# A change to a kernel

A Trainium2 kernel in raw Bass. Each change is traced through the code before it is run; then its result is given, and at the end why.

## The inputs

From the reference program:

~~~python
kernel_name = 'mk_flamingo_gated_d2_seqx_r4_8d3de0'
~~~

The reference program's inputs, by name, type and shape:

~~~text
x: float32 [16, 256, 256]
ctx_1024: float32 [16, 256, 256]
g_xattn: float32 [2]
g_ffn: float32 [2]
L0_xattn_Wq: float32 [256, 256]
L0_xattn_Wk: float32 [256, 256]
L0_xattn_Wv: float32 [256, 256]
L0_ffn_gate_w: float32 [32, 256]
L0_ffn_e_bias: float32 [32]
L0_ffn_up_w: float32 [32, 128, 256]
L0_ffn_down_w: float32 [32, 256, 128]
L0_ffn_shared_up_w: float32 [512, 256]
L0_ffn_shared_down_w: float32 [256, 512]
L1_xattn_wq: float32 [256, 256]
L1_xattn_bq: float32 [256]
L1_xattn_wk: float32 [256, 256]
L1_xattn_bk: float32 [256]
L1_xattn_wv: float32 [256, 256]
L1_xattn_bv: float32 [256]
L1_xattn_wo: float32 [256, 256]
L1_xattn_bo: float32 [256]
L1_ffn_W_fc: float32 [1024, 256]
L1_ffn_W_proj: float32 [256, 1024]
~~~

## The kernel

This version passes the check below. Parts that the changes do not touch are left out, as marked.

~~~python
from contextlib import ExitStack
import numpy as np
import concourse.bass as bass
from concourse import mybir
F32 = mybir.dt.float32
F16 = mybir.dt.float16
ALU = mybir.AluOpType
ACT = mybir.ActivationFunctionType
AX_X = mybir.AxisListType.X
P = 128
NB, SEQ, D = 16, 256, 256
DT = D // P
PAIR = 2
T = PAIR * SEQ
TT = T // P
GROUPS = NB // PAIR
EXPERTS, SHARED = 32, 4
CHUNKS = EXPERTS + SHARED
FC = 8
TOP_GROUPS, TOP_K = 4, 6
EXPERT_GROUPS = 8
ROUTED_SCALE = 2.5
HEADS, HD = 16, 16
STEPS, BETA, THRESHOLD = 5, 0.9, 1.0
EPS = 1e-5
SX = 16.0
SW = 256.0
SR = 8.0
SV = 16.0
SM = 16.0
SF = 1.0 / 16.0
BIG = 1.0e30
WEIGHTS = {}
def pack(part, sizes):
    at = 0
    for name, n in sizes:
        WEIGHTS[name] = (part, at, n)
        at += n
    return at
STAGES = 3
# ... lines 41 to 44 left out
ROUNDS = (7, 2)
STAGE = tuple(-(-c // (r * STAGES)) for c, r in zip(_cols, ROUNDS))
WCOLS = tuple(n * r * STAGES for n, r in zip(STAGE, ROUNDS))
CONSTS = {}
CCOLS = 0
# ... lines 50 to 53 left out
HEAD = 4
class Signal:
    def __init__(self, sem, events):
        self.sem = sem
        self.events = list(events)
    def at(self, g, event):
        return HEAD + g * len(self.events) + self.events.index(event) + 1
def wait(eng, sem, value):
    if not isinstance(value, int) or value > 0:
        eng.wait_ge(sem, value)
class Banks:
    def __init__(self, banks, full, read, steps):
        self.banks, self.full, self.read, self.steps = banks, full, read, list(steps)
    def bank(self, step):
        return self.banks[self.steps.index(step) % len(self.banks)]
    def reader(self, step):
        return self.read[self.steps.index(step) % len(self.banks)]
    def full_at(self, g, step):
        return g * len(self.steps) + self.steps.index(step) + 1
    def read_at(self, g, step, done=1):
        k, n = self.steps.index(step), len(self.banks)
        return HEAD + g * len(range(k % n, len(self.steps), n)) + k // n + done
    def wait_free(self, eng, g, step):
        wait(eng, self.reader(step), self.read_at(g, step, 0))
    def wait_full(self, eng, g, step):
        eng.wait_ge(self.full, self.full_at(g, step))
    def wait_read(self, eng, g, step):
        eng.wait_ge(self.reader(step), self.read_at(g, step))
def constants():
    c = np.zeros((P, CCOLS), np.float32)
    def put(name, a):
        o, n = CONSTS[name]
        c[:a.shape[0], o:o + n] = a.reshape(a.shape[0], n)
# ... lines 87 to 108 left out
def build(nc, x, ctx, gates, weights0, weights1, consts, ebias, bqk, bv, bo, x_mid, den_mid, out):
    with ExitStack() as whole:
        sem = lambda name: whole.enter_context(nc.semaphore(name))
        psum = [whole.enter_context(nc.psum_tensor(f"bank{b}", [P, 512], F32)) for b in range(8)]
        def sb(name, shape, dt=F32, to=whole):
            return to.enter_context(nc.sbuf_tensor(name, shape, dt))
# ... lines 115 to 125 left out
        def const(name):
            o, n = CONSTS[name]
            return table[:, o:o + n]
# ... lines 129 to 132 left out
        def weight(part, name, start, n):
            layer, at, _ = WEIGHTS[name]
            return part[layer][:, at + start:at + start + n]
# ... lines 136 to 164 left out
            def _(act):
                act.wait_ge(consts_in, 6 * 16)
                nc.scalar.activation(tanh_g[:, :], gate_in[:, :], ACT.Tanh).then_inc(tanh_done, 1)
                for k, _, before, rounds in packs:
                    n = STAGE[k]
                    with act.Fori(0, rounds) as i:
                        for s in range(STAGES):
                            act.wait_ge(loaded[s], (i + before) * 16 + 16)
                            nc.scalar.activation(w_hi[k][:, bass.ds(i * (STAGES * n) + s * n, n)], stage[:, s, 0:n],
                                                 ACT.Copy, scale=SW).then_inc(rounded, 1)
# ... lines 175 to 192 left out
        def parts3(a_hi, a_lo, b_hi, b_lo):
            return ((a_hi, b_hi), (a_hi, b_lo), (a_lo, b_hi))
        def product(pe, dst, pairs):
            todo = [ab for a_hi, a_lo, b_hi, b_lo in pairs for ab in parts3(a_hi, a_lo, b_hi, b_lo)]
            for n, (a, b) in enumerate(todo):
                mm = pe.matmul(dst, a, b, start=n == 0, stop=n == len(todo) - 1)
            return mm
        def run(main, *sides):
            never = 1000
            slots = [next(side, never) for side in sides]
            def until(now):
                for n, side in enumerate(sides):
                    while slots[n] <= now:
                        slots[n] = next(side, never)
            for now, _ in enumerate(main):
                until(now)
            until(never - 1)
        def transposes(pe, bank, src, dt):
            for tt in range(TT):
                mm = pe.transpose(bank[:, tt * P:(tt + 1) * P], src[:, tt, dt * P:(dt + 1) * P], ident)
            return mm
        with ExitStack() as first:
# ... lines 215 to 254 left out
            FILL = {"ctx0": 0, "ctx1": 0, "k0": 2, "k1": 3, "v0": 4, "v1": 5, "x0": 7, "x1": 7, "q0": 9, "q1": 10,
# ... lines 256 to 279 left out
            def previous(sig, g, k):
                return HEAD + g * len(sig.events) + k + 1
            block = first.enter_context(nc.Block())
            def attend_sp(sp, i, j):
                p = j
                wait(sp, x_out[p], 16 * i)
                sp.dma_start(x_tok[p][:, :, :], x[2 * i + j]).then_inc(x_in[p], 16)
                g = 2 * i + j
                if not isinstance(g, int) or g > 0:
                    ring.wait_full(sp, g - 1, "ctx1")
                sp.dma_start(ctx_tok[:, :, :], ctx[2 * i + j]).then_inc(ctx_in, 16)
            def attend_pe(pe, i, j):
                p, g = j, 2 * i + j
                def fill(step):
                    ring.wait_free(pe, g, step)
                    return ring.bank(step)
                def project(s, a_hi, a_lo, src):
                    for m in range(2):
                        yield FILL[f"{s}{m}"]
                        b = fill(f"{s}{m}")
                        for dt in range(DT):
                            ring.wait_read(pe, g, f"{src}{dt}")
                        product(pe, b[:, :], [(weight(w_hi, f"w{s}0", dt * D + m * P, P),
                                               weight(w_lo, f"w{s}0", dt * D + m * P, P),
                                               a_hi[:, dt, :], a_lo[:, dt, :]) for dt in range(DT)]) \
                            .then_inc(ring.full, 1)
# ... lines 306 to 374 left out
                def high(step, hi, scale):
                    yield FILL[step]
                    ring.wait_full(act, g, step)
                    nc.scalar.activation(hi, ring.bank(step)[:, :], ACT.Copy, scale=scale).then_inc(hi_done.sem, 1)
                def high_turned(s):
                    act.wait_ge(turned.sem, turned.at(g, s))
                    nc.scalar.activation(rot_hi[s][:, :, :], rot[s][:, 0:2, :], ACT.Copy).then_inc(hi_done.sem, 1)
# ... lines 382 to 405 left out
            def moments_of(dve, sig, src):
                for tt in range(TT):
                    nc.vector.bn_stats(stats[:, tt, :], src[:, tt, :])
                dve.drain()
                for tt in range(TT):
                    nc.vector.bn_aggr(moments[:, tt, :], stats[:, tt, :])
                dve.drain()
                nc.vector.tensor_scalar(var_eps[:, :], moments[:, :, 1], EPS, None, ALU.add).then_inc(sig.sem, 1)
            def normalise(dve, sig, k, rs, g, src):
                dve.wait_ge(rs.sem, rs.at(g, f"{k}"))
                for tt in range(TT):
                    ins = nc.vector.tensor_scalar(xn[:, tt, :], src[:, tt, :], moments[:, tt, 0:1], rstd[:, tt:tt + 1],
                                                  ALU.subtract, ALU.mult)
                ins.then_inc(sig.sem, 1)
            def low_of_bank(dve, rg, sig, g, step, key, hi, lo, scale, cols=slice(None), rows=slice(None)):
                dve.wait_ge(sig.sem, sig.at(g, key))
                nc.vector.scalar_tensor_tensor(out=lo, in0=rg.bank(step)[rows, cols], scalar=scale, in1=hi,
                                               op0=ALU.mult, op1=ALU.subtract).then_inc(rg.reader(step), 1)
            def attend_dve(dve, i, j):
                p, g = j, 2 * i + j
                def low(step, hi, lo, scale):
                    yield FILL[step]
                    low_of_bank(dve, ring, hi_done, g, step, step, hi, lo, scale)
                def turn(s):
                    cos = const(f"c{s}").unsqueeze(1).to_broadcast([P, PAIR, SEQ])
                    sin = const(f"s{s}").unsqueeze(1).to_broadcast([P, PAIR, SEQ])
                    for m, (fa, fb) in enumerate(((cos, sin), (sin, cos))):
                        yield FILL[f"{s}{m}"]
                        ring.wait_full(dve, g, f"{s}{m}")
                        src = ring.bank(f"{s}{m}")[:, :].rearrange("p (b t) -> p b t", b=PAIR)
                        for n, f in enumerate((fa, fb)):
                            ins = nc.vector.tensor_tensor(
                                rot[s][:, 2 * m + n, :].rearrange("p (b t) -> p b t", b=PAIR), src, f, ALU.mult)
                        ins.then_inc(ring.reader(f"{s}{m}"), 1)
                def values(n):
                    yield from low(f"v{n}", v_hi[:, 2 * n:2 * n + 2, :].rearrange("p t d -> p (t d)"),
                                   v_lo[:, 2 * n:2 * n + 2, :].rearrange("p t d -> p (t d)"), SV / (SX * SW))
# ... lines 443 to 491 left out
            def low_of_turned(dve, g, s):
                dve.wait_ge(hi_done.sem, hi_done.at(g, s))
                nc.vector.tensor_tensor(rot_lo[s][:, :, :], rot[s][:, 0:2, :], rot_hi[s][:, :, :], ALU.subtract) \
                  .then_inc(lo_done.sem, 1)
            def router(dve, g):
                V = nc.vector
                def done(ins):
                    dve.drain()
# ... lines 500 to 545 left out
            def attend_pool(pool, i, j):
                g = 2 * i + j
                def power(k):
                    pool.wait_ge(norm.sem, norm.at(g, f"var{k}"))
                    nc.gpsimd.tensor_tensor(rstd[:, :], var_eps[:, :], minus_half[:, :], ALU.pow) \
                      .then_inc(rsqrt.sem, 1)
                def turn(s):
                    for m in range(2):
                        ring.wait_read(pool, g, f"{s}{m}")
                    nc.gpsimd.tensor_tensor(rot[s][:, 0, :], rot[s][:, 0, :], rot[s][:, 2, :], ALU.subtract)
                    nc.gpsimd.tensor_tensor(rot[s][:, 1, :], rot[s][:, 1, :], rot[s][:, 3, :], ALU.add) \
                      .then_inc(turned.sem, 1)
# ... lines 558 to 561 left out
                yield FILL["q1"] + 1
                turn("q")
                yield FILL["o1"] + 1
                power(1)
            def experts_pe(pe, i, j):
                p, g = j, 2 * i + j
                def up(e):
                    wait(pe, relu_done.sem, previous(relu_done, g, e - 2))
                    product(pe, hbank[e % 2][:, :],
                            [(weight(w_hi, "up", (e * DT + dt) * P, P), weight(w_lo, "up", (e * DT + dt) * P, P),
                              xf_hi[p][:, dt, :], xf_lo[p][:, dt, :]) for dt in range(DT)]).then_inc(up_done.sem, 1)
                def spread(e):
                    wait(pe, gated_done.sem, previous(gated_done, g, e - 1))
                    pe.matmul(cbank[:, :], pick16[0:96, e:e + 1].to_broadcast([96, P]), comb_t[p][:, :],
                              start=True, stop=True).then_inc(cb_done.sem, 1)
                def down(e):
                    pe.wait_ge(hid_lo_done.sem, hid_lo_done.at(g, e))
                    if e == 0:
                        wait(pe, x_done.sem, previous(x_done, g, -1))
                    for tt in range(TT):
                        hi, lo = (h[:, e % 3, tt * P:(tt + 1) * P] for h in (hid_hi, hid_lo))
                        for n, (a, b) in enumerate(parts3(hi, lo, weight(w_hi, "down", e * D, D),
                                                          weight(w_lo, "down", e * D, D))):
                            mm = pe.matmul(acc[tt // 2][:, (tt % 2) * D:(tt % 2 + 1) * D], a, b,
                                           start=e == 0 and n == 0 and tt % 2 == 0,
                                           stop=e == CHUNKS - 1 and n == 2, skip_group_check=True)
                    mm.then_inc(down_done.sem, 1)
# ... lines 589 to 634 left out
            def experts_pool(pool, i, j):
                g = 2 * i + j
                for e in range(CHUNKS):
                    if e < EXPERTS:
                        pool.wait_ge(gated_done.sem, gated_done.at(g, e))
                    else:
                        pool.wait_ge(relu_done.sem, relu_done.at(g, e))
                    wait(pool, hid_lo_done.sem, previous(hid_lo_done, g, e - 3))
                    by = gated if e < EXPERTS else relu
                    nc.gpsimd.tensor_tensor(hid[:, e % 3, :], relu[:, e % 2, :], by[:, e % 2, :], ALU.mult) \
                      .then_inc(hid_done.sem, 1)
                    yield
            def experts_sp(sp, i, j):
                g = 2 * i + j
                sp.wait_ge(x_done.sem, x_done.at(g, 1))
                sp.dma_start(x_mid[g], x_tok[j][:, :, :]).then_inc(x_out[j], 16)
            def both(eng, attend, experts):
                for _ in attend(eng, 0, 0):
                    pass
                with eng.Fori(0, GROUPS // 2 - 1) as i:
                    for j in range(2):
                        run(experts(eng, i, j), attend(eng, i + j, 1 - j))
                last = GROUPS // 2 - 1
                run(experts(eng, last, 0), attend(eng, last, 1))
                run(experts(eng, last, 1), iter(()))
            @block.sync
            def _(sp):
                attend_sp(sp, 0, 0)
                attend_sp(sp, 0, 1)
                with sp.Fori(0, GROUPS // 2 - 1) as i:
                    for j in range(2):
                        experts_sp(sp, i, j)
                        attend_sp(sp, i + 1, j)
                for j in range(2):
                    experts_sp(sp, GROUPS // 2 - 1, j)
                for j in range(2):
                    sp.wait_ge(x_out[j], 16 * (GROUPS // 2))
            @block.tensor
            def _(pe):
                pe.wait_ge(preset, 1)
                both(pe, attend_pe, experts_pe)
            @block.scalar
            def _(act):
                both(act, attend_act, experts_act)
            @block.vector
            def _(dve):
                for p in range(2):
                    nc.vector.memset(comb_t[p][64:96, :], 0.0)
                nc.vector.memset(g_pad[:, :, EXPERT_GROUPS:], BIG)
                nc.vector.memset(e_pad[:, :, EXPERTS:], BIG).then_inc(preset, 1)
                dve.wait_ge(preset, 1)
                both(dve, attend_dve, experts_dve)
            @block.gpsimd
            def _(pool):
                for s in (norm, rsqrt, hi_done, lo_done, turned, combined, up_done, relu_done, cb_done, gated_done,
                          hid_done, hid_hi_done, hid_lo_done, down_done, x_done):
                    pool.sem_inc(s.sem, HEAD)
                for s in ring.read:
                    pool.sem_inc(s, HEAD)
                both(pool, attend_pool, experts_pool)
        layer0.close()
        with ExitStack() as second:
            x_tok = sb("x1_tok", [P, TT, D], to=second)
            x_res = [sb(f"x1_res{p}", [P, TT, D], to=second) for p in range(2)]
            ctx_tok = sb("ctx1_tok", [P, TT, D], to=second)
            xn = sb("xn1", [P, TT, D], to=second)
# ... lines 701 to 712 left out
            NPR = 4
# ... lines 714 to 720 left out
            proj = sb("proj", [P, 2, D], to=second)
            xf_hi, xf_lo = (sb(f"xf1_{n}", [P, DT, T], F16, second) for n in ("hi", "lo"))
            relu = sb("relu1", [P, 2, T], to=second)
            hid = sb("hid1", [P, 2, T], to=second)
            hid_hi, hid_lo = (sb(f"hid1_{n}", [P, 2, T], F16, second) for n in ("hi", "lo"))
            drive, leak, spike, spikes = (sb(n, [P, TT * D], to=second) for n in ("drive", "leak", "spike", "spikes"))
            mem = [sb(f"mem{k}", [P, TT * D], to=second) for k in range(2)]
            acc, ubank = psum[0:2], psum[2]
            heads = range(HEADS)
            ROW = HEADS + 4
            SLOTS = PAIR * ROW
            MAX = tuple(b * ROW for b in range(PAIR))
            TURN = tuple(b * ROW + HEADS for b in range(PAIR))
            MIX_LAG = 2
            firsts = Banks(psum[3:4], sem("b_first_full"), [sem("b_first_read")],
                           [s for b in range(PAIR) for s in (*(f"{b}max{h}" for h in heads), f"{b}turn")])
            seconds = Banks(psum[4:6], sem("b_second_full"), [sem(f"b_second_read{b}") for b in range(2)],
                            [f"{b}exp{h}" for b in range(PAIR) for h in heads])
            FRONT = {"ctx0": 3, "ctx1": 4, "k0": 6, "k1": 8, "x0": 11, "x1": 12, "q0": 14, "q1": 16,
                     "v0": 18, "v1": 20}
            front = Banks(psum[6:7], sem("b_front_full"), [sem("b_front_read")], list(FRONT))
            MIXED = tuple((b + 2) * ROW for b in range(PAIR))
            WO = (MIXED[1] + 1, MIXED[1] + 6)
            NORM, F_AT, UP_AT, UP_STEP, DOWN_LAG = WO[1] + 1, WO[1] + 5, WO[1] + 7, 4, 5
            DRIVE_AT = UP_AT + UP_STEP * (FC - 1) + DOWN_LAG + 1
            FIRE_STEP = 4
            def fire_slot(k, c):
                return DRIVE_AT + 1 + FIRE_STEP * (2 * (k - 2) + c) // 2
            FIRED_AT = DRIVE_AT + 1 + FIRE_STEP * STEPS
            tail = Banks(psum[7:8], sem("b_tail_full"), [sem("b_tail_read")],
                         ["wo0", "wo1", "f0", "f1"] + [f"up{f}" for f in range(FC)])
            TAIL_TURNS = FIRED_AT // SLOTS
            x_in, ctx_in, res_in, x_out = (sem(f"b_{n}") for n in ("x_in", "ctx_in", "res_in", "x_out"))
            norm = Signal(sem("b_norm"), ["var0", "xn0"])
            norm_f = Signal(sem("b_norm_f"), ["var0", "xn0"])
            rsqrt, rsqrt_f = Signal(sem("b_rsqrt"), ["0"]), Signal(sem("b_rsqrt_f"), ["0"])
            front_hi = Signal(sem("b_front_hi"), ["ctx0", "ctx1", "k0", "k1", "x0", "x1", "q0", "q1"])
            front_lo = Signal(sem("b_front_lo"), ["k0", "k1", "q0", "q1"])
            values = Signal(sem("b_values"), range(TT))
            stacked = [sem(f"b_stacked{b}") for b in range(PAIR)]
            STACKED = 6 * 16
            max_high = Signal(sem("b_max_high"), ["0max", "1max"])
            max_stacked = sem("b_max_stacked")
            mixing = Signal(sem("b_mixing"), [f"{b}head{h}" for b in range(PAIR) for h in heads])
# ... lines 765 to 767 left out
            att_done = Signal(sem("b_att_done"), range(PAIR))
            att_high = Signal(sem("b_att_high"), range(PAIR))
# ... lines 770 to 782 left out
            passed, pool_passed = sem("b_passed"), sem("b_pool_passed")
            heads_start = (norm, norm_f, rsqrt, rsqrt_f, front_hi, front_lo, values, max_high, mixing, mix_read,
                           inverted, att_done, att_high, att_low, x_mixed, tail_hi, hid_done, hid_hi_done,
                           hid_lo_done, down_done, driven, potential, over, counted, fired)
            block = second.enter_context(nc.Block())
            def exists(g, first=0):
                return not isinstance(g, int) or first <= g < GROUPS
            def groups(eng, front_of, attention_of, tail_of):
                def beside(g, p):
                    sides = [tail_of(eng, g - turn, (p + turn) % 2, turn)
                             for turn in range(TAIL_TURNS, 0, -1) if exists(g - turn)]
                    if exists(g + 1):
                        sides.append(front_of(eng, g + 1, 1 - p))
                    run(attention_of(eng, g, p), *sides)
# ... lines 797 to 802 left out
                for g in range(GROUPS - 1, GROUPS + TAIL_TURNS):
                    beside(g, g % 2)
            def in_turn(turn, steps):
                for slot, work, *args in sorted(steps, key=lambda s: s[0]):
                    if slot // SLOTS == turn:
                        yield slot % SLOTS
                        work(*args)
            def load(sp, g):
                sp.dma_start(ctx_tok[:, :, :], ctx[g]).then_inc(ctx_in, 16)
                sp.dma_start(x_tok[:, :, :], x_mid[g]).then_inc(x_in, 16)
            def stack(sp, g, p, b):
                for stack, first_tile, roles in ((k_stack, 0, (qk_hi, qk_hi, qk_lo)), (q_stack, 2, (qk_hi, qk_lo, qk_hi))):
                    for r, part in enumerate(roles):
                        sp.dma_start(stack[b][r * HD:(r + 1) * HD, :, :],
                                     part[p][:, first_tile:first_tile + 2, b * SEQ:(b + 1) * SEQ]).then_inc(stacked[b], 16)
            def stack_max(sp, g, b):
                firsts.wait_read(sp, g, f"{b}turn")
                sp.dma_start(q_stack[b][96:97, :, :], max_hi[:, :]).then_inc(max_stacked, 16)
                sp.dma_start(q_stack[b][97:98, :, :], max_lo[:, :]).then_inc(max_stacked, 16)
            def invert(sp, g, b):
                n = g * PAIR + b + 1
                sp.wait_ge(mix_read.sem, mix_read.at(g, f"{b}1"))
                sp.dma_start(den[:, :], mixed[HD:HD + 97:32, :, :]).then_inc(den_in, 16)
                sp.wait_ge(inverted.sem, inverted.at(g, b))
                sp.dma_start(den_mid[b].rearrange("c (r k) -> (c r) k", k=den.shape[1]), den_inv[:, :]).then_inc(den_saved, 16)
                sp.wait_ge(den_saved, 16 * n)
                for c in range(4):
                    sp.dma_start(inverse[32 * c:32 * c + 32, :, :].rearrange("p n q -> p (n q)"),
                                 den_mid[b, c].partition_broadcast(32)).then_inc(inverse_in, 16)
            @block.sync
            def _(sp):
                sp.wait_ge(preset, 1)
                load(sp, 0)
                def stacks(g, p, b):
                    sp.wait_ge(front_lo.sem, front_lo.at(g, "q1"))
                    if exists(g - 1):
                        sp.sem_inc(passed, 1)
                        seconds.wait_full(sp, g - 1, f"{b}exp{HEADS - 1}")
                    stack(sp, g, p, b)
                def beside(g, p):
                    if exists(g - 1):
                        stack_max(sp, g - 1, 0)
                    if exists(g - 2):
                        wait(sp, x_out, HEAD + 16 * (g - 3))
                        sp.dma_start(x_res[p][:, :, :], x_mid[g - 2]).then_inc(res_in, 16)
                    if exists(g + 1):
                        sp.wait_ge(norm.sem, norm.at(g, "xn0"))
                        sp.sem_inc(passed, 1)
                        front.wait_full(sp, g, "ctx1")
                        load(sp, g + 1)
                    if exists(g - 2):
                        invert(sp, g - 2, 1)
                    if exists(g):
                        stacks(g, p, 0)
                    if exists(g - 1):
                        stack_max(sp, g - 1, 1)
                        invert(sp, g - 1, 0)
                    if exists(g):
                        stacks(g, p, 1)
                    if exists(g - 3):
                        sp.wait_ge(fired.sem, fired.at(g - 3, 0))
                        sp.dma_start(out[g - 3], x_res[1 - p][:, :, :]).then_inc(x_out, 16)
                for g in range(TAIL_TURNS):
                    beside(g, g % 2)
# ... lines 867 to 872 left out
            def front_pe(pe, g, p):
                def fill(step):
                    front.wait_free(pe, g, step)
                    return front.bank(step)
                for dt in range(DT):
                    yield FRONT[f"ctx{dt}"]
                    if dt == 0:
                        pe.wait_ge(ctx_in, 16 * (g + 1))
                    transposes(pe, fill(f"ctx{dt}"), ctx_tok, dt).then_inc(front.full, 1)
                def project(s, a_hi, a_lo, src):
                    for m in range(2):
                        yield FRONT[f"{s}{m}"]
                        b = fill(f"{s}{m}")
                        front.wait_read(pe, g, f"{src}1")
                        product(pe, b[:, :], [(weight(w_hi, f"w{s}1", dt * D + m * P, P),
                                               weight(w_lo, f"w{s}1", dt * D + m * P, P),
                                               a_hi[:, dt, :], a_lo[:, dt, :]) for dt in range(DT)]) \
                            .then_inc(front.full, 1)
                yield from project("k", ct_hi, ct_lo, "ctx")
                for dt in range(DT):
                    yield FRONT[f"x{dt}"]
                    pe.wait_ge(norm.sem, norm.at(g, "xn0"))
                    transposes(pe, fill(f"x{dt}"), xn, dt).then_inc(front.full, 1)
                yield from project("q", xt_hi, xt_lo, "x")
                for n in range(2):
                    yield FRONT[f"v{n}"]
                    b = fill(f"v{n}")
                    for half in range(2):
# ... lines 901 to 906 left out
            def attention_pe(pe, g, p):
                def maxima(b, h):
                    if h == 0:
                        pe.wait_ge(stacked[b], (g + 1) * STACKED)
                    firsts.wait_free(pe, g, f"{b}max{h}")
                    bank = firsts.bank(f"{b}max{h}")
                    for qt in range(2):
                        mm = pe.matmul(bank[:, qt * SEQ:(qt + 1) * SEQ], q_stack[b][0:96, h, qt * P:(qt + 1) * P],
                                       k_stack[b][0:96, h, :], start=True, stop=True)
                    mm.then_inc(firsts.full, 1)
                def turn(b):
                    firsts.wait_free(pe, g, f"{b}turn")
                    bank = firsts.bank(f"{b}turn")
                    for qt in range(2):
                        mm = pe.transpose(bank[0:HEADS, qt * P:(qt + 1) * P], row_max[:, qt, :], ident)
                    mm.then_inc(firsts.full, 1)
                def scores(g, b, h):
                    if h == 0:
                        pe.wait_ge(max_stacked, (g * PAIR + b + 1) * 32)
                    seconds.wait_free(pe, g, f"{b}exp{h}")
                    bank = seconds.bank(f"{b}exp{h}")
                    for kt in range(2):
                        mm = pe.matmul(bank[:, kt * SEQ:(kt + 1) * SEQ], k_stack[b][0:98, h, kt * P:(kt + 1) * P],
                                       q_stack[b][0:98, h, :], start=True, stop=True)
                    mm.then_inc(seconds.full, 1)
                def mix(g, p, b, h):
                    n, half, c = h // 8, (h // 4) % 2, h % 4
                    if h == 0:
                        pe.wait_ge(values.sem, values.at(g, 2 * b + 1))
                    if h % 8 == 0:
                        pe.wait_ge(mix_read.sem, mix_read.at(g, f"{b}{n}") - 1)
                    seconds.wait_read(pe, g, f"{b}exp{h}")
                    for kt in range(2):
                        mm = pe.matmul(ubank[32 * c:32 * c + 32, half * SEQ:(half + 1) * SEQ],
                                       v_one[p][:, 2 * b + kt, h, :], prob[:, h % NPR, kt, :],
                                       start=kt == 0, stop=kt == 1, tile_position=(0, 32 * c))
                    mm.then_inc(mixing.sem, 1)
                for s in range(SLOTS):
# ... lines 945 to 952 left out
                    if exists(g) and h == HEADS:
                        turn(b)
                    yield
            def project_out(pe, g, b):
                tail.wait_free(pe, g, f"wo{b}")
                pe.wait_ge(att_low.sem, att_low.at(g, b))
                for qt in range(2):
                    mm = product(pe, tail.bank(f"wo{b}")[:, qt * D:(qt + 1) * D],
                                 [(att_hi[:, n, qt * P:(qt + 1) * P], att_lo[:, n, qt * P:(qt + 1) * P],
                                   weight(w_hi, "wo", n * D, D), weight(w_lo, "wo", n * D, D)) for n in range(4)])
                mm.then_inc(tail.full, 1)
            def tail_pe(pe, g, p, turn):
                def turn_f(dt):
                    if dt == 0:
                        pe.wait_ge(norm_f.sem, norm_f.at(g, "xn0"))
                    tail.wait_free(pe, g, f"f{dt}")
                    transposes(pe, tail.bank(f"f{dt}"), xn, dt).then_inc(tail.full, 1)
                def up(f):
                    tail.wait_free(pe, g, f"up{f}")
                    product(pe, tail.bank(f"up{f}")[:, :],
                            [(weight(w_hi, "fc", (f * DT + dt) * P, P), weight(w_lo, "fc", (f * DT + dt) * P, P),
                              xf_hi[:, dt, :], xf_lo[:, dt, :]) for dt in range(DT)]).then_inc(tail.full, 1)
                def down(f):
                    if f == 0:
                        pe.wait_ge(driven.sem, driven.at(g, 1) - 2)
                    pe.wait_ge(hid_lo_done.sem, hid_lo_done.at(g, f))
                    for tt in range(TT):
                        hi, lo = (h[:, f % 2, tt * P:(tt + 1) * P] for h in (hid_hi, hid_lo))
                        for n, (a, b) in enumerate(parts3(hi, lo, weight(w_hi, "proj", f * D, D),
                                                          weight(w_lo, "proj", f * D, D))):
                            mm = pe.matmul(acc[tt // 2][:, (tt % 2) * D:(tt % 2 + 1) * D], a, b,
                                           start=f == 0 and n == 0 and tt % 2 == 0,
                                           stop=f == FC - 1 and n == 2, skip_group_check=True)
                    mm.then_inc(down_done.sem, 1)
                yield from in_turn(turn, [(WO[b], project_out, pe, g, b) for b in range(PAIR)]
                                   + [(F_AT + dt, turn_f, dt) for dt in range(DT)]
                                   + [(UP_AT + UP_STEP * f, up, f) for f in range(FC)]
                                   + [(UP_AT + UP_STEP * f + DOWN_LAG, down, f) for f in range(FC)])
            @block.tensor
            def _(pe):
                pe.wait_ge(preset, 1)
                groups(pe, front_pe, attention_pe, tail_pe)
            def front_act(act, g, p):
                def high(step, hi):
                    yield FRONT[step]
                    front.wait_full(act, g, step)
                    nc.scalar.activation(hi, front.bank(step)[:, :], ACT.Copy, scale=SX).then_inc(front_hi.sem, 1)
                def biased(first, s, n):
                    for m in range(2):
                        yield FRONT[f"{s}{m}"]
                        front.wait_full(act, g, f"{s}{m}")
                        nc.scalar.activation(qk[:, m, :], front.bank(f"{s}{m}")[:, :], ACT.Identity,
                                             bias=bias_qk[:, n + m:n + m + 1], scale=1 / (SX * SW)) \
                          .then_inc(front.reader(f"{s}{m}"), 1)
                        front.wait_read(act, g, f"{s}{m}")
                        if s == "k":
                            for st in stacked:
                                wait(act, st, (g - 1) * STACKED)
                        nc.scalar.activation(qk_hi[p][:, first + m, :], qk[:, m, :], ACT.Copy).then_inc(front_hi.sem, 1)
# ... lines 1012 to 1017 left out
            def attention_act(act, g, p):
                def evacuate(g, b, n):
                    act.wait_ge(mixing.sem, mixing.at(g, f"{b}head{8 * n + 7}"))
                    act.wait_ge(att_done.sem, att_done.at(g, b) - 1)
                    nc.scalar.activation(mixed[:, n, :], ubank[:, :], ACT.Copy).then_inc(mix_read.sem, 1)
                for s in range(SLOTS):
# ... lines 1024 to 1035 left out
                    if exists(g) and h == HEADS:
                        firsts.wait_full(act, g, f"{b}turn")
                        wait(act, max_stacked, (g * PAIR + b) * 32)
                        nc.scalar.activation(max_hi[:, :], firsts.bank(f"{b}turn")[0:HEADS, 0:SEQ], ACT.Copy,
                                             scale=-1 / SM).then_inc(max_high.sem, 1)
                    yield
            def tail_act(act, g, p, turn):
                def high_att(b):
                    act.wait_ge(att_done.sem, att_done.at(g, b))
                    nc.scalar.activation(att_hi[:, :, :], att[:, :, :], ACT.Copy).then_inc(att_high.sem, 1)
                def high_f(dt):
                    tail.wait_full(act, g, f"f{dt}")
                    nc.scalar.activation(xf_hi[:, dt, :], tail.bank(f"f{dt}")[:, :], ACT.Copy, scale=SX) \
                      .then_inc(tail_hi.sem, 1)
                def rectify(f):
                    tail.wait_full(act, g, f"up{f}")
                    act.wait_ge(hid_done.sem, hid_done.at(g, f) - 2)
                    nc.scalar.activation(relu[:, f % 2, :], tail.bank(f"up{f}")[:, :], ACT.Relu,
                                         scale=SF ** 0.5 / (SX * SW)).then_inc(tail.reader(f"up{f}"), 1)
                def high(f):
                    act.wait_ge(hid_done.sem, hid_done.at(g, f))
                    act.wait_ge(down_done.sem, down_done.at(g, f) - 2)
                    nc.scalar.activation(hid_hi[:, f % 2, :], hid[:, f % 2, :], ACT.Copy).then_inc(hid_hi_done.sem, 1)
                def drive_out():
                    act.wait_ge(down_done.sem, down_done.at(g, FC - 1))
                    act.wait_ge(fired.sem, fired.at(g, 0) - 1)
                    for n in range(2):
                        nc.scalar.activation(drive[:, n * 2 * D:(n + 1) * 2 * D], acc[n][:, :], ACT.Copy,
                                             scale=1 / (SW * SF)).then_inc(driven.sem, 1)
                def square(f):
                    tail.wait_read(act, g, f"up{f}")
                    act.wait_ge(hid_lo_done.sem, hid_lo_done.at(g, f) - 2)
                    nc.scalar.activation(hid[:, f % 2, :], relu[:, f % 2, :], ACT.Square).then_inc(hid_done.sem, 1)
                yield from in_turn(turn, [(MIXED[b] + 3 + b, high_att, b) for b in range(PAIR)]
                                   + [(F_AT + dt, high_f, dt) for dt in range(DT)]
                                   + [(UP_AT + UP_STEP * f, rectify, f) for f in range(FC)]
                                   + [(UP_AT + UP_STEP * f + 1, square, f) for f in range(FC)]
                                   + [(UP_AT + UP_STEP * f + 2, high, f) for f in range(FC)]
                                   + [(DRIVE_AT, drive_out)])
            @block.scalar
            def _(act):
                groups(act, front_act, attention_act, tail_act)
            V = nc.vector
            def front_dve(dve, g, p):
                def low(step, hi, lo):
                    yield FRONT[step]
                    low_of_bank(dve, front, front_hi, g, step, step, hi, lo, SX)
                def low_qk(first, s):
                    for m in range(2):
                        yield FRONT[f"{s}{m}"]
                        dve.wait_ge(front_hi.sem, front_hi.at(g, f"{s}{m}"))
                        V.tensor_tensor(qk_lo[p][:, first + m, :], qk[:, m, :], qk_hi[p][:, first + m, :], ALU.subtract) \
                         .then_inc(front_lo.sem, 1)
                for dt in range(DT):
                    yield from low(f"ctx{dt}", ct_hi[:, dt, :], ct_lo[:, dt, :])
                yield FRONT["k0"]
                dve.wait_ge(x_in, 16 * (g + 1))
                moments_of(dve, norm, x_tok)
                yield from low_qk(0, "k")
                yield FRONT["k1"] + 1
                normalise(dve, norm, 0, rsqrt, g, x_tok)
                for dt in range(DT):
                    yield from low(f"x{dt}", xt_hi[:, dt, :], xt_lo[:, dt, :])
                yield from low_qk(2, "q")
                for n in range(2):
                    yield FRONT[f"v{n}"]
                    front.wait_full(dve, g, f"v{n}")
                    if n == 0:
                        wait(dve, mixing.sem, mixing.at(g - 2, f"1head{HEADS - 1}"))
                    for half in range(2):
                        ins = V.scalar_tensor_tensor(
                            out=v_one[p][:, 2 * n + half, :, 0:HD],
                            in0=front.bank(f"v{n}")[:, half * D:(half + 1) * D].rearrange("p (h d) -> p h d", h=HEADS),
                            scalar=1 / (SX * SW), in1=bias_v[:, :].rearrange("p (h d) -> p h d", h=HEADS),
                            op0=ALU.mult, op1=ALU.add).then_inc(values.sem, 1)
                    dve.wait_ge(values.sem, values.at(g, 2 * n + 1))
                    dve.sem_inc(front.reader(f"v{n}"), 1)
            def attention_dve(dve, g, p):
                for s in range(SLOTS):
                    b, h = divmod(s, ROW)
                    if exists(g) and h in heads:
                        firsts.wait_full(dve, g, f"{b}max{h}")
                        V.tensor_reduce(row_max[:, :, h], firsts.bank(f"{b}max{h}")[:, :].rearrange("p (q k) -> p q k", q=2),
                                        AX_X, ALU.max).then_inc(firsts.reader(f"{b}max{h}"), 1)
                    if exists(g) and h == HEADS:
                        low_of_bank(dve, firsts, max_high, g, f"{b}turn", f"{b}max", max_hi[:, :], max_lo[:, :],
                                    -1 / SM, cols=slice(0, SEQ), rows=slice(0, HEADS))
                    yield
            def tail_dve(dve, g, p, turn):
                xs = x_res[p][:, :, :].rearrange("p t d -> p (t d)")
                def invert(b):
                    dve.wait_ge(den_in, 16 * (g * PAIR + b + 1))
                    V.reciprocal(den_inv[:, :], den[:, :]).then_inc(inverted.sem, 1)
                def divide(b):
                    dve.wait_ge(inverse_in, 64 * (g * PAIR + b + 1))
                    dve.wait_ge(att_low.sem, att_low.at(g, b) - 1)
                    V.tensor_tensor(att[:, :, :], mixed[:, :, :], inverse[:, :, :], ALU.mult).then_inc(att_done.sem, 1)
                def low_att(b):
                    dve.wait_ge(att_high.sem, att_high.at(g, b))
                    V.tensor_tensor(att_lo[:, :, :].rearrange("p n q -> p (n q)"), att[:, :, :].rearrange("p n q -> p (n q)"),
                                    att_hi[:, :, :].rearrange("p n q -> p (n q)"), ALU.subtract).then_inc(att_low.sem, 1)
                def add_attention(b):
                    tail.wait_full(dve, g, f"wo{b}")
                    V.scalar_tensor_tensor(out=proj[:, :, :], in0=tail.bank(f"wo{b}")[:, :].rearrange("p (q d) -> p q d", q=2),
                                           scalar=1 / SW, in1=bias_o[:, :].unsqueeze(1).to_broadcast([P, 2, D]),
                                           op0=ALU.mult, op1=ALU.add).then_inc(tail.reader(f"wo{b}"), 1)
                    tail.wait_read(dve, g, f"wo{b}")
                    if b == 0:
                        dve.wait_ge(res_in, 16 * (g + 1))
                    rows = x_res[p][:, 2 * b:2 * b + 2, :]
                    V.scalar_tensor_tensor(out=rows, in0=proj[:, :, :], scalar=step_of[:, 2:3], in1=rows,
                                           op0=ALU.mult, op1=ALU.add).then_inc(x_mixed.sem, 1)
                def moments_f():
                    dve.wait_ge(x_mixed.sem, x_mixed.at(g, 1))
                    moments_of(dve, norm_f, x_res[p])
                def low_f(dt):
                    low_of_bank(dve, tail, tail_hi, g, f"f{dt}", f"f{dt}", xf_hi[:, dt, :], xf_lo[:, dt, :], SX)
                def low_hid(f):
                    dve.wait_ge(hid_hi_done.sem, hid_hi_done.at(g, f))
                    V.tensor_tensor(hid_lo[:, f % 2, :], hid[:, f % 2, :], hid_hi[:, f % 2, :], ALU.subtract) \
                     .then_inc(hid_lo_done.sem, 1)
                def integrate(k, c):
                    if k == 2:
                        dve.wait_ge(driven.sem, driven.at(g, c))
                    else:
                        dve.wait_ge(potential.sem, potential.at(g, (k - 1, c)))
                    cols = slice(c * 2 * D, (c + 1) * 2 * D)
                    before = drive if k == 2 else mem[(k - 1) % 2]
                    V.scalar_tensor_tensor(out=leak[:, cols], in0=before[:, cols], scalar=BETA, in1=drive[:, cols],
                                           op0=ALU.mult, op1=ALU.add)
                    dve.drain()
                    if k > 3:
                        dve.wait_ge(counted.sem, counted.at(g, (k - 2, c)))
                    V.scalar_tensor_tensor(out=mem[k % 2][:, cols], in0=before[:, cols], scalar=THRESHOLD,
                                           in1=leak[:, cols], op0=ALU.is_gt, op1=ALU.subtract, reverse1=True) \
                     .then_inc(potential.sem, 1)
                def add_spikes():
                    dve.wait_ge(counted.sem, counted.at(g, (STEPS, 1)))
                    V.scalar_tensor_tensor(out=xs, in0=spikes[:, :], scalar=step_of[:, 3:4], in1=xs,
                                           op0=ALU.mult, op1=ALU.add).then_inc(fired.sem, 1)
                yield from in_turn(turn, [(MIXED[b] + b, invert, b) for b in range(PAIR)]
                                   + [(MIXED[b] + 3 + b, divide, b) for b in range(PAIR)]
                                   + [(MIXED[b] + 4 + b, low_att, b) for b in range(PAIR)]
                                   + [(WO[b], add_attention, b) for b in range(PAIR)]
                                   + [(NORM, moments_f), (NORM + 2, normalise, dve, norm_f, 0, rsqrt_f, g, x_res[p])]
                                   + [(F_AT + dt, low_f, dt) for dt in range(DT)]
                                   + [(UP_AT + UP_STEP * f + 3, low_hid, f) for f in range(FC)]
                                   + [(fire_slot(k, c), integrate, k, c) for k in range(2, STEPS + 1) for c in range(2)]
                                   + [(FIRED_AT, add_spikes)])
            @block.vector
            def _(dve):
                for t in (*q_stack, *k_stack):
                    V.memset(t[:, :, :].bitcast(F32), 0.0)
                dve.drain()
                for t in k_stack:
                    V.memset(t[96:98, :, :], SM)
                for t in v_one:
                    ins = V.memset(t[:, :, :, :], 1.0)
                ins.then_inc(preset, 1)
                groups(dve, front_dve, attention_dve, tail_dve)
            def power(pool, sig, rs, g):
                pool.wait_ge(sig.sem, sig.at(g, "var0"))
                nc.gpsimd.tensor_tensor(rstd[:, :], var_eps[:, :], minus_half[:, :], ALU.pow).then_inc(rs.sem, 1)
            def front_pool(pool, g, p):
                yield FRONT["k0"]
                power(pool, norm, rsqrt, g)
            def tail_pool(pool, g, p, turn):
                def count(k, c):
                    cols = slice(c * 2 * D, (c + 1) * 2 * D)
# ... lines 1205 to 1211 left out
                    else:
# ... lines 1213 to 1219 left out
                        nc.gpsimd.tensor_tensor(spikes[:, cols], spikes[:, cols], spike[:, cols], ALU.add) \
                          .then_inc(counted.sem, 1)
                yield from in_turn(turn, [(NORM, power, pool, norm_f, rsqrt_f, g)]
                                   + [(DRIVE_AT + 1, count, 1, c) for c in range(2)]
                                   + [(fire_slot(k, c), count, k, c) for k in range(2, STEPS + 1) for c in range(2)])
            @block.gpsimd
            def _(pool):
                for s in heads_start:
                    pool.sem_inc(s.sem, HEAD)
                for s in (*firsts.read, *seconds.read, *front.read, *tail.read, x_out):
                    pool.sem_inc(s, HEAD)
                groups(pool, front_pool, lambda pool, g, p: iter(range(SLOTS)), tail_pool)
def kernel(**inputs):
# ... lines 1233 to 1235 left out
    def tokens(v):
        return np.ascontiguousarray(v.reshape(GROUPS, TT, P, D).transpose(0, 2, 1, 3))
    def rows(w, cols=None):
        w = w if cols is None else w[:, cols]
        return w.reshape(DT, P, -1).transpose(1, 0, 2).reshape(P, -1)
    def up(w):
        return w.reshape(-1, P, DT, P).transpose(3, 0, 2, 1).reshape(P, -1)
    def down(w):
        return w.reshape(D, -1, P).transpose(2, 1, 0).reshape(P, -1)
# ... lines 1245 to 1269 left out
    aps = [nc.dram_tensor(k, v.shape, F32, kind="ExternalInput").ap() for k, v in arrays.items()]
    x_mid = nc.dram_tensor("x_mid", (GROUPS, P, TT, D), F32, kind="Internal").ap()
    out = nc.dram_tensor("out_x", (GROUPS, P, TT, D), F32, kind="ExternalOutput").ap()
    den_mid = nc.dram_tensor("den_mid", (PAIR, 4, 4 * SEQ), F32, kind="Internal").ap()
# ... lines 1274 to 1278 left out
~~~

## The check

Each version is built for the chip and then run in the instruction-level simulator with its race detector on. The run must end, and the outputs must be finite and agree with the reference within bounds. A version can fail by a data race, a semaphore race, a deadlock, NaN or inf, wrong values, a read of memory that it has not written, or a refusal by the build. The simulator fills memory that was never written with NaN and refuses most reads of bytes that still belong to an earlier tile.

## Change 1, to the kernel above

~~~diff
--- before.py
+++ after.py
@@ -736,14 +736,14 @@
                            [s for b in range(PAIR) for s in (*(f"{b}max{h}" for h in heads), f"{b}turn")])
             seconds = Banks(psum[4:6], sem("b_second_full"), [sem(f"b_second_read{b}") for b in range(2)],
                             [f"{b}exp{h}" for b in range(PAIR) for h in heads])
-            FRONT = {"ctx0": 3, "ctx1": 4, "k0": 6, "k1": 8, "x0": 11, "x1": 12, "q0": 14, "q1": 16,
-                     "v0": 18, "v1": 20}
+            FRONT = {s: 2 + 2 * n for n, s in enumerate(("ctx0", "ctx1", "k0", "k1", "x0", "x1", "q0", "q1", "v0", "v1"))}
             front = Banks(psum[6:7], sem("b_front_full"), [sem("b_front_read")], list(FRONT))
             MIXED = tuple((b + 2) * ROW for b in range(PAIR))
-            WO = (MIXED[1] + 1, MIXED[1] + 6)
-            NORM, F_AT, UP_AT, UP_STEP, DOWN_LAG = WO[1] + 1, WO[1] + 5, WO[1] + 7, 4, 5
+            DIVIDE = (MIXED[0] + 5, MIXED[1] + 6)
+            WO = (DIVIDE[1] - 1, DIVIDE[1] + 3)
+            NORM, F_AT, UP_AT, UP_STEP, DOWN_LAG = WO[1] + 2, WO[1] + 5, WO[1] + 8, 4, 6
             DRIVE_AT = UP_AT + UP_STEP * (FC - 1) + DOWN_LAG + 1
-            FIRE_STEP = 4
+            FIRE_STEP = 3
             def fire_slot(k, c):
                 return DRIVE_AT + 1 + FIRE_STEP * (2 * (k - 2) + c) // 2
             FIRED_AT = DRIVE_AT + 1 + FIRE_STEP * STEPS
@@ -985,7 +985,7 @@
                                            stop=f == FC - 1 and n == 2, skip_group_check=True)
                     mm.then_inc(down_done.sem, 1)
                 yield from in_turn(turn, [(WO[b], project_out, pe, g, b) for b in range(PAIR)]
-                                   + [(F_AT + dt, turn_f, dt) for dt in range(DT)]
+                                   + [(F_AT + 2 * dt, turn_f, dt) for dt in range(DT)]
                                    + [(UP_AT + UP_STEP * f, up, f) for f in range(FC)]
                                    + [(UP_AT + UP_STEP * f + DOWN_LAG, down, f) for f in range(FC)])
             @block.tensor
@@ -1066,8 +1066,8 @@
                     tail.wait_read(act, g, f"up{f}")
                     act.wait_ge(hid_lo_done.sem, hid_lo_done.at(g, f) - 2)
                     nc.scalar.activation(hid[:, f % 2, :], relu[:, f % 2, :], ACT.Square).then_inc(hid_done.sem, 1)
-                yield from in_turn(turn, [(MIXED[b] + 3 + b, high_att, b) for b in range(PAIR)]
-                                   + [(F_AT + dt, high_f, dt) for dt in range(DT)]
+                yield from in_turn(turn, [(DIVIDE[b], high_att, b) for b in range(PAIR)]
+                                   + [(F_AT + 2 * dt, high_f, dt) for dt in range(DT)]
                                    + [(UP_AT + UP_STEP * f, rectify, f) for f in range(FC)]
                                    + [(UP_AT + UP_STEP * f + 1, square, f) for f in range(FC)]
                                    + [(UP_AT + UP_STEP * f + 2, high, f) for f in range(FC)]
@@ -1078,11 +1078,11 @@
             V = nc.vector
             def front_dve(dve, g, p):
                 def low(step, hi, lo):
-                    yield FRONT[step]
+                    yield FRONT[step] + 1
                     low_of_bank(dve, front, front_hi, g, step, step, hi, lo, SX)
                 def low_qk(first, s):
                     for m in range(2):
-                        yield FRONT[f"{s}{m}"]
+                        yield FRONT[f"{s}{m}"] + 1
                         dve.wait_ge(front_hi.sem, front_hi.at(g, f"{s}{m}"))
                         V.tensor_tensor(qk_lo[p][:, first + m, :], qk[:, m, :], qk_hi[p][:, first + m, :], ALU.subtract) \
                          .then_inc(front_lo.sem, 1)
@@ -1098,7 +1098,7 @@
                     yield from low(f"x{dt}", xt_hi[:, dt, :], xt_lo[:, dt, :])
                 yield from low_qk(2, "q")
                 for n in range(2):
-                    yield FRONT[f"v{n}"]
+                    yield FRONT[f"v{n}"] + 1
                     front.wait_full(dve, g, f"v{n}")
                     if n == 0:
                         wait(dve, mixing.sem, mixing.at(g - 2, f"1head{HEADS - 1}"))
@@ -1174,11 +1174,11 @@
                     V.scalar_tensor_tensor(out=xs, in0=spikes[:, :], scalar=step_of[:, 3:4], in1=xs,
                                            op0=ALU.mult, op1=ALU.add).then_inc(fired.sem, 1)
                 yield from in_turn(turn, [(MIXED[b] + b, invert, b) for b in range(PAIR)]
-                                   + [(MIXED[b] + 3 + b, divide, b) for b in range(PAIR)]
-                                   + [(MIXED[b] + 4 + b, low_att, b) for b in range(PAIR)]
-                                   + [(WO[b], add_attention, b) for b in range(PAIR)]
-                                   + [(NORM, moments_f), (NORM + 2, normalise, dve, norm_f, 0, rsqrt_f, g, x_res[p])]
-                                   + [(F_AT + dt, low_f, dt) for dt in range(DT)]
+                                   + [(DIVIDE[b], divide, b) for b in range(PAIR)]
+                                   + [(DIVIDE[b] + 1, low_att, b) for b in range(PAIR)]
+                                   + [(WO[b] + 1, add_attention, b) for b in range(PAIR)]
+                                   + [(NORM, moments_f), (NORM + 1, normalise, dve, norm_f, 0, rsqrt_f, g, x_res[p])]
+                                   + [(F_AT + 2 * dt + 1, low_f, dt) for dt in range(DT)]
                                    + [(UP_AT + UP_STEP * f + 3, low_hid, f) for f in range(FC)]
                                    + [(fire_slot(k, c), integrate, k, c) for k in range(2, STEPS + 1) for c in range(2)]
                                    + [(FIRED_AT, add_spikes)])
~~~

### Trace

1. Hunks in order.
 - Constants: `FRONT` becomes 2, 4, 6, ..., 20. A new `DIVIDE` appears, and `WO`, `NORM`, `F_AT`, `UP_AT`, `DOWN_LAG`, `DRIVE_AT` and `FIRE_STEP` move. These touch bank 6 (front), bank 7 (tail), acc and the fire buffers.
 - `tail_pe`: `turn_f` at `F_AT + 2 * dt` (xn, bank 7).
 - `tail_act`: `high_att` at `DIVIDE[b]` (att, att_hi), `high_f` at `F_AT + 2 * dt` (xf_hi).
 - `front_dve`: `low`, `low_qk` and the value step come one slot later.
 - `tail_dve`: `divide` at `DIVIDE[b]`, `low_att` at `DIVIDE[b] + 1`, `add_attention` at `WO[b] + 1`, `normalise` at `NORM + 1`, `low_f` at `F_AT + 2 * dt + 1`.

2. Numbers. `ROW` = 20, `SLOTS` = 40, `MIXED` = (40, 60).
 - Before: WO (61, 66), NORM 67, F_AT 71, UP_AT 73, DRIVE_AT 107, FIRED_AT 108 + 20 = 128.
 - After: DIVIDE (45, 66), WO (65, 69), NORM 71, F_AT 74, UP_AT 77, DRIVE_AT 77 + 28 + 6 + 1 = 112, FIRED_AT 113 + 15 = 128.
 - `TAIL_TURNS` stays 3, so the Sync engine's hard-coded `g - 2` and `g - 3` still fit.

3. Does the single tail bank keep the order of its `steps`? PE per group: wo0 at 65, wo1 at 69, f0 at 74, f1 at 76, up0 at 77, up7 at 105. In one `beside`, up7 of the older group falls on turn 2 slot 25, and wo0 of the newer group on turn 1 slot 25. The sides list runs from turn 3 down to turn 1, so up7 is issued first. The counter values of `full_at` and `read_at` match this order. Closed.

4. Front bank. PE fills at 2, 4, ..., 20 and DVE reads one slot later, before the next fill. `moments_of` at 6 follows `low("ctx1")` at 5, and `normalise` at 9 follows `low_qk` k1 at 9 in generator order. The q0 write of `qk[:, 0, :]` needs PE's q0 bank. That fill waits for the read of x1, which DVE does after `low_qk` of k. Closed.

5. xn, rstd and moments are shared by front and tail. Front uses them in slots 6 to 13, tail in slots 31 to 37. Before the next front `normalise`, DVE passes `low_f(1)` at 77, whose `tail_hi` wait follows PE's f1 transpose. Before the tail `normalise` at slot 32, DVE passed the x1 low at slot 13. Closed.

6. Expert path. `down(f)` at 77 + 4f + 6 follows `low_hid(f)` at + 3. `high(f)` at + 2 waits for `down_done` of f - 2, issued two slots before. `drive_out` at 112 follows down(7) at 111. Fire slots are 113, 114, 116, 117, 119, 120, 122, 123, and `integrate` keeps its `potential` and `counted` waits. `count` is partly left out; nothing is claimed of its body. No cycle shows.

7. att_hi has a single buffer for both b. Its reader is `project_out(0)` on PE at 65. Its next writer is `high_att(1)` on ACT at 66, whose only wait is `act.wait_ge(att_done.sem, att_done.at(g, b))`. Does anything hold that write until PE has read?
 - The signal comes from `divide(1)`, which waits for `inverse_in` and for `att_low.at(g, 1) - 1`, that is, for `low_att(0)`. `low_att(0)` only enables `project_out(0)`; it does not show that it finished.
 - Before: `add_attention(0)` stood at DVE slot 61 with `tail.wait_full(dve, g, "wo0")`, and `divide(1)` at 64. DVE's program therefore waited for wo0 before signalling `att_done`.
 - After: `divide(1)` is at 66 and `add_attention(0)` at 65 + 1 = 66. The sort `key=lambda s: s[0]` is stable and the `divide` entries precede the `add_attention` entries in the list. `divide(1)` now comes first, and the old order through wo0 is gone.

8. Could other waits of slot 26 supply the order? In a middle group, DVE's main loop at s = 26 waits in `firsts.wait_full` for `1max6`. If PE issues that maximum in slot 26, it comes after `project_out(0)` in slot 25. The Trainium skill's TensorE page says matmuls start and complete in program order, so this would cover the read. The PE lines that place it are left out. So middle groups may be safe.

9. The last group. The printed loop `for g in range(GROUPS - 1, GROUPS + TAIL_TURNS)` calls `beside(8, 0)`, where group 7 is in turn 1. `exists(8)` is false, so DVE's `if exists(g) and h in heads` does nothing. `exists(9)` is false too, so there is no front side. What remains near slot 26:
 - DVE: group 6's `low_hid(6)` at 104, slot 24, waits for `hid_hi_done` from ACT. `invert(1)` of group 7 at slot 20 waits for `den_in`. Neither follows `project_out(0)`.
 - ACT: group 6's `rectify(7)` at slot 25 waits for up7, which PE issued before wo0. `square(7)` at slot 26 waits for that read and for `low_hid(5)`. `high(6)` at slot 23 waits for `down(4)`. The first ACT wait for a tail fill after wo0 is `high_f(0)` at slot 34.
 - `evacuate` for b = 1 waits for `mixing` and `att_done` of b = 0; by `MIXED[1]` its work must be over before slot 20.
 - Group 5's fire work in turn 3 ends at slot 8.

10. The DMA path to `divide(1)` for group 7. Sync's `invert(sp, 7, 1)` waits for `mix_read`, `inverted` and `den_saved`. Before it, Sync waits for `x_out` of groups up to 5. No wait on `tail.full` for wo0 lies there. Group 7's b = 1 scores belong to slots before 20 of this block, as `MIXED[1]` = 60 implies, so ACT's left-out exponential has no head of group 8 to wait for in slot 26.

11. So for g = 7, PE's `product` in `project_out(0)` reads `att_hi[:, n, ...]` (24 matmuls over two qt, as stationary operand). ACT may meanwhile run `nc.scalar.activation(att_hi[:, :, :], att[:, :, :], ACT.Copy)` for b = 1. Both depend on `low_att(0)`, and neither waits for the other. The engines are independent processors ordered only by semaphores, as the Trainium skill's architecture overview states. att_lo is different: `low_att(1)` at 67 follows `add_attention(0)`, hence wo0 full, and is safe.

12. Other reuse of att_hi: `high_att(0)` of the next group comes at slot 5, after ACT has waited for f0 at slot 34, which PE issues after wo1. Closed. `att` itself: `divide(1)` waits for `low_att(0)`, which followed `high_att(0)`. Closed.

13. Weighing: tail order, front bank, xn and the expert path hold on the printed lines. The write of att_hi at DIVIDE[1] against the read by `project_out(0)` is left without order in the draining block, where the attention loop's incidental waits are absent. No deadlock or illegal operand stands ahead of it. The forecast is a data race on att_hi between ACT and PE.

Verdict before the run: it fails with a data race (chance of passing: 12 in 100).

### Result

The version failed with a data race.

~~~text
RaceCondition: Single-core race (core 0)
WRITE(att_hi) without proper synchronization with prior op READ(att_hi) which is PE instruction #9922, but this WRITE is only synchronized with PE instructions through #9920.
Prior Instruction I-12821 :  PE Matmult out=[dt.float32@bank7_set:[[512, 128], [1, 256]]] in=[dt.float16@w1_lo_set+1536:[[6660, 128], [1, 256]], dt.float16@att_hi_set:[[1024, 128], [1, 128]]] start_tensor_calc=False stop_tensor_calc=False tile_size=(128, 128) tile_position=(0, 0) 
Current Instruction I-14692 : ACT Activation wait:S[b_att_done]>=20 out=[dt.float16@att_hi_set:[[1024, 128], [1, 1024]]] in=[dt.float32@att_set:[[1024, 128], [1, 1024]], 0, 1, 0] func=ActivationFunctionType.Copy  update:S[b_att_high]++1
~~~

## Trying a fix

Step 11 names this fault. The wait `S[b_att_done]>=20` is 4 + 2·7 + 1 + 1, so the writer is `high_att(1)` of group 7; the bank7 read is `project_out(0)`. ACT must wait for `wo0` itself, instead of depending on where the DVE list puts `divide`.

~~~diff
--- before.py
+++ after.py
@@ -1042,4 +1042,6 @@
             def tail_act(act, g, p, turn):
                 def high_att(b):
+                    if b > 0:
+                        tail.wait_full(act, g, f"wo{b - 1}")
                     act.wait_ge(att_done.sem, att_done.at(g, b))
                     nc.scalar.activation(att_hi[:, :, :], att[:, :, :], ACT.Copy).then_inc(att_high.sem, 1)
~~~

The `tail.full` increment for `wo0` sits on the last matmul of `project_out(0)`, after every read of `att_hi`. That product needs `low_att(0)` and the older group's `rectify(7)`, which ACT runs at slot 25, before `high_att(1)` at slot 26, so no cycle appears. PE alone raises this count, in order. The `b` = 0 write already follows `f0`. The remaining risk is a second fault in left-out lines. Chance of passing: 88 in 100.

The patched version passed the check.

The run confirms that ACT's own wait on `tail.full` for wo0 removes the reported race and brings no deadlock in the check; the patched version was not run on a chip. The wait cures the fault: `att_hi` has one buffer, so its second write must follow wo0's reads. The try's "ACT must wait for `wo0` itself" is too strict: DVE passing `add_attention(0)` before `divide(1)`, as it did before the change, would order the write too. Given up is ACT starting `high_att(1)`, and its later steps, before `project_out(0)` ends. The new slots stay, and the order of `divide(1)` and `add_attention(0)` on DVE no longer matters for `att_hi`.

## Why change 1 failed

A buffer's next write must be ordered after another engine's last reads of it have completed, by a wait of the writer's own or through the waits of other engines. Before the change DVE supplied that order by passing `tail.wait_full` for wo0 in `add_attention(0)`, at 61, before `divide(1)`, at 64.

The Trainium skill's architecture overview calls unsynchronised access to the same memory a real hazard. A chip could therefore mix b = 1 values into wo0 (not run).

The trace in hindsight. The forecast was right. Step 7 decided it with the tie at 66 and the stable sort, and step 9 placed it in the draining block.

Step 7 gives `project_out(0)` as the reader of `att_hi`. DVE's `low_att(0)` reads it too; `divide(1)` waits for that one, so the verdict stands.

Step 4 says "DVE reads one slot later". For k and q the bank is read by ACT in `biased`; `low_qk` reads `qk`.

Step 6 says "issued two slots before". `down(f - 2)` is at 75 + 4f and `high(f)` at 79 + 4f, four slots apart.

Step 9 puts DVE's `invert(1)` of group 7 "at slot 20". It is listed at `MIXED[b] + b` = 61, which is slot 21. It still precedes slot 26 and waits only for `den_in`, so the conclusion stands.

Step 11 counts "24 matmuls" as reads of `att_hi`. 16 of the 24 read it; 8 read `att_lo`.

Steps 8, 9 and 10 lean on left-out PE and ACT lines for the middle groups, the slots of `evacuate` and the exponentials. The failing run settles the last group, not what protects the middle ones. In the patched version the new wait orders the write in each group.

To carry over. When a retiming moves the steps of one engine, see which of them change their order; within one slot of one sorted list, the stable sort's list order decides. Then check whether a buffer's reuse relied on the old order, also in the last group, where the main loop's waits are gone.
